# A tiled, pipelined closing phase for the last graph, with new stage orders for the opening and last phases

A Trainium2 kernel in raw Bass, reviewed for correctness before it was run.

## The reference

~~~python
import numpy as np
import jax
import jax.numpy as jnp
def _softmax(x, axis=-1):
    return jax.nn.softmax(x, axis=axis)
def _gelu(x):
    return jax.nn.gelu(x, approximate=True)
def _silu(x):
    return jax.nn.silu(x)
def _sigmoid(x):
    return jax.nn.sigmoid(x)
def _layernorm(x, axis=-1, eps=1e-05):
    m = jnp.mean(x, axis=axis, keepdims=True)
    v = jnp.var(x, axis=axis, keepdims=True)
    return (x - m) / jnp.sqrt(v + eps)
def _scatter_add(tgt, idx, src, axis=0):
    return tgt.at[idx].add(src)
def _segment_sum(src, seg, n):
    return jax.ops.segment_sum(src, seg, n)
kernel_name = 'mk_adj_seq_d2_adj_r2_b2ab8b'
def setup_inputs(seed: int=0):
    np.random.seed(seed)
    _w = jnp.asarray
    def _rec_inputs():
        import jax
        import jax.numpy as jnp
        _gk = jax.random.key(seed)
        x = 7.22e-05 + 1 * jax.random.normal(jax.random.fold_in(_gk, 1), (16, 512, 256), jnp.float32)
        _w = (1.0 + jnp.arange(512, dtype=jnp.float32)) ** (-0.5)
        _w = _w / _w.mean()
        _pij = jnp.clip(0.03125 * _w[:, None] * _w[None, :], 0.0, 1.0)
        _a = jax.random.uniform(jax.random.fold_in(_gk, 2), (16, 512, 512)) < _pij
        _af = _a.astype(jnp.float32)
        adj = _af
        return (x, adj)
    x, adj = _rec_inputs()
    def _L0_gnn_setup():
        import jax, jax.numpy as jnp
        import numpy as np
        import math
        EMBED = 256
        DFF = 256
        B, N = (8, 1024)
        key = jax.random.key(seed)
        ks = jax.random.split(key, 8)
        node_fts = jax.random.normal(ks[0], (B, N, EMBED), dtype=jnp.float32)
        rel_edges = jax.random.randint(ks[1], (B, N, N), 0, 2).astype(jnp.float32)
        s = 1.0 / math.sqrt(EMBED)
        Wq = jax.random.normal(ks[2], (EMBED, DFF), dtype=jnp.float32) * s
        bq = jnp.zeros((DFF,), dtype=jnp.float32)
        Wk = jax.random.normal(ks[3], (EMBED, DFF), dtype=jnp.float32) * s
        bk = jnp.zeros((DFF,), dtype=jnp.float32)
        Wc = jax.random.normal(ks[4], (EMBED, EMBED), dtype=jnp.float32) * s
        gamma = jnp.ones((EMBED,), dtype=jnp.float32)
        beta = jnp.zeros((EMBED,), dtype=jnp.float32)
        return {'node_fts': node_fts, 'rel_edges': rel_edges, 'Wq': Wq, 'bq': bq, 'Wk': Wk, 'bk': bk, 'Wc': Wc, 'gamma': gamma, 'beta': beta}
    _L0_gnn_all = _L0_gnn_setup()
    _L0_gnn_in = {k: v for k, v in _L0_gnn_all.items() if k in ('Wq', 'bq', 'Wk', 'bk', 'Wc', 'gamma', 'beta')}
    del _L0_gnn_all
    def _L1_gnn_setup():
        import jax, jax.numpy as jnp
        import numpy as np
        B, N, D, H = (8, 512, 256, 8)
        DK = D // H
        LN_EPS = 1e-05
        ADJ_MIN = 1e-08
        def _layer_norm(x, gamma, beta):
            mu = jnp.mean(x, axis=-1, keepdims=True)
            var = jnp.mean(jnp.square(x - mu), axis=-1, keepdims=True)
            return (x - mu) * jax.lax.rsqrt(var + LN_EPS) * gamma + beta
        key = jax.random.key(seed)
        ks = jax.random.split(key, 12)
        x = jax.random.normal(ks[0], (B, N, D), dtype=jnp.float32)
        adj = jax.random.uniform(ks[1], (B, N, N), dtype=jnp.float32)
        adj = adj / jnp.sum(adj, axis=-1, keepdims=True)
        s = 1.0 / np.sqrt(D)
        Wq = jax.random.normal(ks[2], (D, D), dtype=jnp.float32) * s
        bq = jnp.zeros((D,), dtype=jnp.float32)
        Wk = jax.random.normal(ks[3], (D, D), dtype=jnp.float32) * s
        bk = jnp.zeros((D,), dtype=jnp.float32)
        Wv = jax.random.normal(ks[4], (D, D), dtype=jnp.float32) * s
        bv = jnp.zeros((D,), dtype=jnp.float32)
        Wo = jax.random.normal(ks[5], (D, D), dtype=jnp.float32) * s
        bo = jnp.zeros((D,), dtype=jnp.float32)
        gamma = jnp.ones((D,), dtype=jnp.float32)
        beta = jnp.zeros((D,), dtype=jnp.float32)
        return {'x': x, 'adj': adj, 'Wq': Wq, 'bq': bq, 'Wk': Wk, 'bk': bk, 'Wv': Wv, 'bv': bv, 'Wo': Wo, 'bo': bo, 'gamma': gamma, 'beta': beta}
    _L1_gnn_all = _L1_gnn_setup()
    _L1_gnn_in = {k: v for k, v in _L1_gnn_all.items() if k in ('Wq', 'bq', 'Wk', 'bk', 'Wv', 'bv', 'Wo', 'bo', 'gamma', 'beta')}
    del _L1_gnn_all
    return {'x': x, 'adj': adj, 'L0_gnn_Wq': _L0_gnn_in['Wq'], 'L0_gnn_bq': _L0_gnn_in['bq'], 'L0_gnn_Wk': _L0_gnn_in['Wk'], 'L0_gnn_bk': _L0_gnn_in['bk'], 'L0_gnn_Wc': _L0_gnn_in['Wc'], 'L0_gnn_gamma': _L0_gnn_in['gamma'], 'L0_gnn_beta': _L0_gnn_in['beta'], 'L1_gnn_Wq': _L1_gnn_in['Wq'], 'L1_gnn_bq': _L1_gnn_in['bq'], 'L1_gnn_Wk': _L1_gnn_in['Wk'], 'L1_gnn_bk': _L1_gnn_in['bk'], 'L1_gnn_Wv': _L1_gnn_in['Wv'], 'L1_gnn_bv': _L1_gnn_in['bv'], 'L1_gnn_Wo': _L1_gnn_in['Wo'], 'L1_gnn_bo': _L1_gnn_in['bo'], 'L1_gnn_gamma': _L1_gnn_in['gamma'], 'L1_gnn_beta': _L1_gnn_in['beta']}
def reference(x, adj, L0_gnn_Wq, L0_gnn_bq, L0_gnn_Wk, L0_gnn_bk, L0_gnn_Wc, L0_gnn_gamma, L0_gnn_beta, L1_gnn_Wq, L1_gnn_bq, L1_gnn_Wk, L1_gnn_bk, L1_gnn_Wv, L1_gnn_bv, L1_gnn_Wo, L1_gnn_bo, L1_gnn_gamma, L1_gnn_beta):
    import jax
    import jax.numpy as jnp
    def _L0_gnn_ref(node_fts, rel_edges, Wq, bq, Wk, bk, Wc, gamma, beta):
        import jax, jax.numpy as jnp
        import numpy as np
        import math
        EMBED = 256
        DFF = 256
        B, N = (8, 1024)
        denom = math.sqrt(DFF)
        q = node_fts @ Wq + bq
        k = node_fts @ Wk + bk
        scores = jnp.einsum('bod,bid->boi', q, k) / denom
        mask = rel_edges == 0
        scores = jnp.where(mask, -1e+18, scores)
        attn = jax.nn.softmax(scores, axis=2)
        attn = jnp.where(mask, 0.0, attn)
        ctx = jnp.einsum('boi,bie->boe', attn, node_fts) @ Wc
        x = node_fts + ctx
        mu = jnp.mean(x, axis=-1, keepdims=True)
        var = jnp.mean(jnp.square(x - mu), axis=-1, keepdims=True)
        out = (x - mu) * jax.lax.rsqrt(var + 1e-05) * gamma + beta
        return out
    def _L1_gnn_ref(x, adj, Wq, bq, Wk, bk, Wv, bv, Wo, bo, gamma, beta):
        import jax, jax.numpy as jnp
        import numpy as np
        B, N, D, H = (8, 512, 256, 8)
        DK = D // H
        LN_EPS = 1e-05
        ADJ_MIN = 1e-08
        def _layer_norm(x, gamma, beta):
            mu = jnp.mean(x, axis=-1, keepdims=True)
            var = jnp.mean(jnp.square(x - mu), axis=-1, keepdims=True)
            return (x - mu) * jax.lax.rsqrt(var + LN_EPS) * gamma + beta
        b, n, d = x.shape
        q = (x @ Wq.T + bq).reshape(b, n, H, DK).transpose(0, 2, 1, 3)
        k = (x @ Wk.T + bk).reshape(b, n, H, DK).transpose(0, 2, 1, 3)
        v = (x @ Wv.T + bv).reshape(b, n, H, DK).transpose(0, 2, 1, 3)
        logits = jnp.einsum('bhqd,bhkd->bhqk', q, k) / np.sqrt(DK)
        logits = logits + jnp.log(jnp.clip(adj, ADJ_MIN, None))[:, None, :, :]
        attn = jax.nn.softmax(logits, axis=-1)
        out = jnp.einsum('bhqk,bhkd->bhqd', attn, v)
        out = out.transpose(0, 2, 1, 3).reshape(b, n, d)
        out = out @ Wo.T + bo
        return _layer_norm(x + out, gamma, beta)
    x = _L0_gnn_ref(x, adj, L0_gnn_Wq, L0_gnn_bq, L0_gnn_Wk, L0_gnn_bk, L0_gnn_Wc, L0_gnn_gamma, L0_gnn_beta)
    x = _L1_gnn_ref(x, adj, L1_gnn_Wq, L1_gnn_bq, L1_gnn_Wk, L1_gnn_bk, L1_gnn_Wv, L1_gnn_bv, L1_gnn_Wo, L1_gnn_bo, L1_gnn_gamma, L1_gnn_beta)
    return x
_drawn_inputs = setup_inputs
def setup_inputs(seed=0):
    import zlib
    import numpy as np
    out = dict(_drawn_inputs(seed))
    spreads = {'L0_gnn_bq': (0.0, 0.1),
     'L0_gnn_bk': (0.0, 0.1),
     'L0_gnn_gamma': (1.0, 0.2),
     'L0_gnn_beta': (0.0, 0.1),
     'L1_gnn_bq': (0.0, 0.1),
     'L1_gnn_bk': (0.0, 0.1),
     'L1_gnn_bv': (0.0, 0.1),
     'L1_gnn_bo': (0.0, 0.1),
     'L1_gnn_gamma': (1.0, 0.2),
     'L1_gnn_beta': (0.0, 0.1)}
    factors = {}
    for name, (base, spread) in spreads.items():
        noise = np.random.default_rng([zlib.crc32(name.encode()), seed]).standard_normal(out[name].shape)
        drawn = base * np.exp(spread * noise) if base else spread * noise
        out[name] = jnp.asarray(drawn.astype(out[name].dtype))
    for name, factor in factors.items():
        out[name] = (out[name] * factor).astype(out[name].dtype)
    return out
~~~

## The kernel before

This version passed the check below.

Parts that the change does not touch are left out, as marked.

~~~python
from contextlib import ExitStack
import concourse.bass as bass
from concourse import mybir
F32 = mybir.dt.float32
F32R = mybir.dt.float32r
BF16 = mybir.dt.bfloat16
ALU = mybir.AluOpType
ACT = mybir.ActivationFunctionType
AX = mybir.AxisListType
P = 128
HEADS = 8
QUADS_PER_GRAPH = 8
PER_GROUP = 4
GROUPS = HEADS // PER_GROUP
MASKED = -1e18
MAX_FLOOR = -1e17
ADJ_MIN = 1e-8
WEIGHT_BUFFERS = 3
LN_EPS = 1e-5
TINY = 1e-30
DMA = 16
class Phase:
    def __init__(self, t, i, j):
        self.t, self.i, self.j = t, i, j
        self.tail, self.back, self.front = (n is not None for n in (t, i, j))
        self.kind = ("steady" if self.front else "last") if self.back else ("first" if self.front else "end")
FIRST = [
    ("split", 0), ("split", 1), ("prepare", 3), ("bias",), ("q0", 0), ("q0", 1), ("u", 0), ("u", 1), ("u", 2), ("max0", 0),
    ("skip_front",), ("max0", 1), ("max0", 2), ("max0", 3), ("u", 3), ("floor",), ("shift0",),
    ("scores0", 0), ("scores0", 1), ("prepare", 0), ("scores0", 2), ("scores0", 3), ("prepare", 1),
    ("context0", 0), ("context0", 1), ("context0", 2), ("context0", 3), ("stats0",), ("norm0",),
    ("transpose", 0), ("transpose", 1), ("prepare", 2), ("q1", 0), ("k1", 0), ("max1", 0, 0),
    ("max1", 0, 1), ("max1", 0, 2), ("max1", 0, 3), ("q1", 1), ("max1", 0, 4), ("v", 0), ("max1", 0, 5),
    ("clip",), ("max1", 0, 6), ("max1", 0, 7), ("max1", 0, 8), ("max1", 0, 9), ("max1", 0, 10),
    ("max1", 0, 11), ("max1", 0, 12), ("k1", 1), ("max1", 0, 13), ("max1", 0, 14), ("max1", 0, 15),
    ("v", 1), ("mrow1", 0),
]
SCHEDULE = [
    ("reciprocal", 1, 0), ("skip_back",), ("split", 0), ("split", 1), ("max1", 1, 0), ("reciprocal", 1, 1),
    ("max1", 1, 1), ("q0", 0), ("q0", 1), ("scores1", 0, 0), ("bias",), ("u", 0), ("reciprocal", 1, 2),
    ("scores1", 0, 1), ("u", 1), ("scores1", 1, 0), ("reciprocal", 1, 3), ("u", 2), ("max0", 0),
    ("normalise", 1), ("scores1", 1, 1), ("max0", 1), ("u", 3), ("high_output", 1), ("max0", 2),
    ("scores1", 2, 0), ("low_output", 1), ("max0", 3), ("max1", 1, 2), ("max1", 1, 3), ("scores1", 2, 1),
    ("floor",), ("project",), ("skip_back",), ("max1", 1, 4), ("max1", 1, 5), ("shift0",), ("max1", 1, 6),
    ("stats1",), ("max1", 1, 7), ("values1", 0), ("values1", 1), ("max1", 1, 8), ("max1", 1, 9),
    ("denominators1", 0), ("scores0", 0), ("scores0", 1), ("skip_back",), ("output",), ("scores0", 2),
    ("scores1", 3, 0), ("scores0", 3), ("norm1",), ("max1", 1, 10), ("residual",), ("max1", 1, 11),
    ("max1", 1, 12), ("denominators1", 1), ("denominators1", 2), ("max1", 1, 13), ("max1", 1, 14),
    ("max1", 1, 15), ("context0", 0), ("scores1", 3, 1), ("mrow1", 1), ("context0", 1), ("context0", 2),
    ("scores1", 4, 0), ("values1", 2), ("scores1", 4, 1), ("mask", 4, 0), ("context0", 3),
    ("scores1", 5, 0), ("denominators1", 3), ("sums_w", 0), ("stats0",), ("norm0",), ("reciprocal", 0, 0),
    ("values1", 3), ("denominators1", 4), ("reciprocal", 0, 1), ("scores1", 5, 1), ("sums_v", 0),
    ("transpose", 0), ("mask", 5, 0), ("scores1", 6, 0), ("values1", 4), ("transpose", 1),
    ("scores1", 6, 1), ("skip_front",), ("values1", 5), ("reciprocal", 0, 2), ("reciprocal", 0, 3),
    ("q1", 0), ("k1", 0), ("normalise", 0), ("scores1", 7, 0), ("denominators1", 5), ("max1", 0, 0),
    ("max1", 0, 1), ("max1", 0, 2), ("scores1", 7, 1), ("q1", 1), ("high_output", 0), ("max1", 0, 3),
    ("max1", 0, 4), ("max1", 0, 5), ("denominators1", 6), ("clip",), ("values1", 6), ("max1", 0, 6),
    ("max1", 0, 7), ("k1", 1), ("max1", 0, 8), ("denominators1", 7), ("max1", 0, 9), ("max1", 0, 10),
    ("values1", 7), ("max1", 0, 11), ("max1", 0, 12), ("max1", 0, 13), ("v", 0), ("max1", 0, 14),
    ("sums_w", 1), ("max1", 0, 15), ("low_output", 0), ("v", 1), ("mrow1", 0), ("sums_v", 1),
]
LAST = [
    ("max1", 1, 0), ("reciprocal", 1, 0), ("reciprocal", 1, 1), ("reciprocal", 1, 2), ("scores1", 0, 0),
    ("scores1", 0, 1), ("high_output", 1), ("reciprocal", 1, 3), ("max1", 1, 1), ("max1", 1, 2),
    ("normalise", 1), ("mask", 0, 1), ("max1", 1, 3), ("scores1", 1, 0), ("max1", 1, 4), ("max1", 1, 5),
    ("scores1", 1, 1), ("scores1", 2, 0), ("low_output", 1), ("max1", 1, 6), ("max1", 1, 7), ("max1", 1, 8),
    ("max1", 1, 9), ("scores1", 2, 1), ("project",), ("scores1", 3, 0), ("stats1",), ("denominators1", 0),
    ("max1", 1, 10), ("denominators1", 1), ("norm1",), ("values1", 0), ("max1", 1, 11), ("max1", 1, 12),
    ("denominators1", 2), ("max1", 1, 13), ("output",), ("max1", 1, 14), ("scores1", 3, 1), ("values1", 1),
    ("values1", 2), ("max1", 1, 15), ("mask", 3, 0), ("residual",), ("mrow1", 1), ("scores1", 4, 0),
    ("scores1", 4, 1), ("scores1", 5, 0), ("mask", 3, 1), ("values1", 3), ("scores1", 5, 1), ("mask", 4, 0),
    ("mask", 4, 1), ("mask", 5, 0), ("denominators1", 3), ("sums_v", 0), ("sums_w", 0), ("scores1", 6, 0),
    ("reciprocal", 0, 0), ("values1", 4), ("reciprocal", 0, 1), ("denominators1", 4), ("scores1", 6, 1),
    ("values1", 5), ("scores1", 7, 0), ("mask", 6, 0), ("denominators1", 5), ("reciprocal", 0, 2),
    ("scores1", 7, 1), ("values1", 6), ("reciprocal", 0, 3), ("mask", 7, 0), ("denominators1", 6),
    ("high_output", 0), ("denominators1", 7), ("mask", 7, 1), ("values1", 7), ("normalise", 0),
    ("sums_v", 1), ("sums_w", 1), ("low_output", 0),
]
ORDERS = {"first": FIRST, "steady": SCHEDULE, "last": LAST, "end": SCHEDULE}
def dve_masks(kind):
    return [s[1:] for s in ORDERS[kind] if s[0] == "mask"]
def masks(ph, by_dve, quad):
    n = sum(1 for q, _ in dve_masks(ph.kind) if q <= quad)
    return n if by_dve else 2 * quad + 2 - n
def masks_before(ph, by_dve):
    n = len(dve_masks("steady"))
    return ph.i * (n if by_dve else 2 * QUADS_PER_GRAPH - n)
MISC_BANKS = 4
MISC_DRAIN = {
    "q0": "dve", "u": "act", "max0": "dve", "scores0": "act",
    "context0": "dve", "transpose": "dve", "q1": "dve", "k1": "dve", "v": "act", "max1": "dve",
    "mrow1": "dve",
    "skip_back": None, "skip_front": None,
}
BACK = ("residual", "mask", "scores1", "values1", "denominators1", "sums_v", "sums_w",
        "reciprocal", "normalise", "high_output", "low_output", "skip_back")
TAIL = ("project", "stats1", "norm1", "output")
SPLIT = ("q0", "transpose", "q1", "k1")
def is_back(stage):
    return stage[0] in BACK or stage[:2] in (("max1", 1), ("mrow1", 1))
def is_tail(stage):
    return stage[0] in TAIL or stage[:2] in (("reciprocal", GROUPS - 1), ("normalise", GROUPS - 1), ("high_output", GROUPS - 1), ("low_output", GROUPS - 1))
def stages(ph):
    def present(stage):
        if stage[0] == "prepare":
            return True
        return ph.tail if is_tail(stage) else ph.back if is_back(stage) else ph.front
    return [s for s in ORDERS[ph.kind] if present(s)]
class MiscBanks:
# ... lines 110 to 147 left out
COLS = ("L0_gnn_bq", "L0_gnn_bk", "L1_gnn_bq", "L1_gnn_bk", "L1_gnn_bv", "L0_gnn_gamma", "L0_gnn_beta")
ROWS = ("L0_gnn_gamma", "L0_gnn_beta", "L1_gnn_bo", "L1_gnn_gamma", "L1_gnn_beta")
def two_layer_graph_attention(nc, x, x_t, adj_t, wq0, wk0, wc0, wq1_t, wk1_t, wv1_t, wo1_t,
                              channel_cols, channel_rows, out):
    B, N, D = x.shape
    T = N // P
    C = D // P
    DK = D // HEADS
# ... lines 156 to 158 left out
    HI_HI, HI_LO, LO_HI, MROW = 0, DK, 2 * DK, 3 * DK
    STACK = 3 * DK + 1
    MAXIMA = PER_GROUP * T
    TILES = HEADS * T
    PAIRS = TILES // 2
    QUADS = GROUPS * T
    STACK_DMAS = 6 * PER_GROUP
    misc = MiscBanks(B)
    with ExitStack() as ctx:
        def sb(name, shape, dt=F32):
            return ctx.enter_context(nc.sbuf_tensor(name, shape, dt))
        def ps(name, shape):
            return ctx.enter_context(nc.psum_tensor(name, shape, F32))
        def sem(name):
            return ctx.enter_context(nc.semaphore(name))
# ... lines 174 to 184 left out
        SCALED = range(3, 6)
# ... lines 186 to 190 left out
        X = sb("X", [P, T, D])
        XTH, XTL = (sb(n, [P, C, N], F32R) for n in ("XTH", "XTL"))
        ADJ = sb("ADJ", [P, T, N])
        ABSENT = sb("ABSENT", [P, T, N], BF16)
        absent = sb("absent", [P, 1])
        Q0H, Q0L = (sb(n, [P, C, N], F32R) for n in ("Q0H", "Q0L"))
        U = sb("U", [P, T, 1 + D + 2])
        bounds0 = sb("bounds0", [P, T, 2])
        MAXIMUM, FLOOR = 0, 1
# ... lines 200 to 203 left out
        XT = P0[:, 0:C, :]
# ... lines 205 to 211 left out
        XNH, XNL = (sb(n, [P, C, N], F32R) for n in ("XNH", "XNL"))
# ... lines 213 to 215 left out
        QS = sb("QS", [STACK, HEADS, N], F32R)
        KS = sb("KS", [STACK, HEADS, N], F32R)
        V = sb("V", [P, T, D])
        CLIP = sb("CLIP", [P, T, N])
        PR = [sb(f"PR{n}", [P, PER_GROUP, N]) for n in range(WEIGHT_BUFFERS)]
# ... lines 221 to 227 left out
        OTH, OTL = (sb(n, [P, C, N], F32R) for n in ("OTH", "OTL"))
# ... lines 229 to 234 left out
        WQT, WKT, BQ_WIDE = res[:, 0:C, :], res[:, C:2 * C, :], xn[:, 0:C, 0:P]
        MISC = [ps(f"misc{n}", [P, N]) for n in range(MISC_BANKS)]
        ST = [ps(f"scores{n}", [P, N]) for n in range(2)]
        PV = ps("values", [P, N])
        DEN = ps("denominators", [P, N])
        SPREAD_BANKS = [bank[:, D * half:D * (half + 1)] for bank in (ST[1], PV) for half in range(2)]
# ... lines 241 to 292 left out
        denominators_out = sem("denominators_out")
        normalised = sem("normalised")
        output_high = sem("output_high")
        output_low = sem("output_low")
        proj_filled = sem("proj_filled")
        z_added = sem("z_added")
        stats1_ready = sem("stats1_ready")
        rstd1_ready = sem("rstd1_ready")
        zn_ready = sem("zn_ready")
        res_ready = sem("res_ready")
        out_ready = sem("out_ready")
        out_stored = sem("out_stored")
        FOLDED_LOADS, FIRST_LOADS, REST_LOADS = 2, 1 + 1, 4 + 1
        CONSTS = 9
        block = ctx.enter_context(nc.Block())
        def misc_bank(ph, *stage):
            return MISC[misc.bank(ph, *stage)]
        def wait_drained(eng, ph, *stage):
            e = MISC_DRAIN[stage[0]]
            eng.wait_ge(misc_drained[e], misc.count(ph, e, *stage))
        def wait_filled(eng, ph, *stage):
            eng.wait_ge(misc_filled, misc.count(ph, "fill", *stage))
        def graph_of(ph, g):
            return ph.t if g == GROUPS - 1 else ph.i
        def mask_operands(quad, pair):
            w = PR[quad % WEIGHT_BUFFERS][:, 2 * pair:2 * pair + 2, :]
            return w, CLIP[:, quad % T, :].unsqueeze(1).broadcast_to([P, 2, N])
        def run(eng, step):
# ... lines 321 to 325 left out
            step(Phase(B - 1, None, None))
        def follow(ph, do):
            for stage, *where in stages(ph):
                if stage in do:
                    do[stage](ph, *where)
        @block.sync
        def _(sp):
            def load_stacks(g, heads=range(PER_GROUP)):
                for h in heads:
                    part = slice(DK * h, DK * (h + 1))
                    for stack, parts in ((QS, (Q1H, Q1H, Q1L)), (KS, (K1H, K1L, K1H))):
                        for row, src in zip((HI_HI, HI_LO, LO_HI), parts):
                            sp.dma_start(stack[row:row + DK, PER_GROUP * g + h, :].bitcast(F32),
                                         src[part, g, :].bitcast(F32)).then_inc(stack_loaded[g], DMA)
            def load_mrow(g):
                row = QS[MROW:STACK, PER_GROUP * g:PER_GROUP * (g + 1), :].bitcast(F32)
                sp.dma_start(row.rearrange("o h (t q) -> o (h t) q", q=P),
                             nm1[g][:].bitcast(F32)).then_inc(mrow_loaded[g], DMA)
            def load_xt(j):
                sp.dma_start(XT, x_t[j].rearrange("(c p) n -> p c n", p=P)).then_inc(xt_loaded, DMA)
            def load_x(j):
                sp.dma_start(X[:], x[j].rearrange("(t p) e -> p t e", p=P)).then_inc(x_loaded, DMA)
            def load_adj(j):
                sp.dma_start(ADJ[:], adj_t[j].rearrange("(t p) q -> p t q", p=P)).then_inc(adj_loaded, DMA)
            def load_second_mrow(ph):
                wait_drained(sp, ph, "mrow1", 1)
                load_mrow(1)
            def store(i):
                sp.wait_ge(out_ready, i + 1)
                sp.dma_start(out[i].rearrange("(t p) e -> p t e", p=P), z[:]).then_inc(out_stored, DMA)
            def finish_front(ph):
                i, j = ph.i, ph.j
                sp.wait_ge(misc_drained["dve"], misc.count_before(ph, "k1", 0))
                if ph.front:
                    load_xt(j)
                load_stacks(0, range(PER_GROUP // 2))
                if ph.front:
                    sp.wait_ge(adj_clipped, i + 1)
                    load_adj(j)
                load_stacks(0, range(PER_GROUP // 2, PER_GROUP))
                sp.wait_ge(misc_drained["dve"], misc.count_before(ph, "mrow1", 0))
                load_mrow(0)
                load_stacks(1)
                if ph.front:
                    load_x(j)
            for w, src in zip(raw_weights[:2], (wq0, wk0)):
                sp.dma_start(w, src.rearrange("(c p) e -> p c e", p=P)).then_inc(folded_loaded, DMA)
            sp.dma_start(cols[:], channel_cols).then_inc(first_loaded, DMA)
            load_xt(0)
            sp.dma_start(raw_weights[RAW_C0], wc0.rearrange("(c p) e -> p c e", p=P)).then_inc(first_loaded, DMA)
            load_adj(0)
            for w, src in zip(raw_weights[3:], (wq1_t, wk1_t, wv1_t, wo1_t)):
                sp.dma_start(w, src.rearrange("(c p) e -> p c e", p=P)).then_inc(rest_loaded, DMA)
            sp.dma_start(rows, channel_rows).then_inc(rest_loaded, DMA)
            load_x(0)
            first = Phase(None, 0, 1)
            finish_front(first)
            load_second_mrow(first)
            with sp.Fori(1, B - 1) as i:
                ph = Phase(i - 1, i, i + 1)
                finish_front(ph)
                store(i - 1)
                load_second_mrow(ph)
            last = Phase(B - 2, B - 1, None)
            finish_front(last)
            store(B - 2)
            load_second_mrow(last)
            store(B - 1)
            sp.wait_ge(out_stored, B * DMA + 1)
        @block.tensor
        def _(pe):
            def fill(ph, *stage):
                before = misc.before(ph, *stage)
                if before is not None:
                    pe.wait_ge(misc_drained[before[0]], before[1])
                return misc_bank(ph, *stage)
            pe.wait_ge(ident_ready, 1)
            pe.wait_ge(folded_loaded, FOLDED_LOADS * DMA)
            for bank, raw in ((MISC[0], raw_weights[RAW_Q0]), (MISC[1], raw_weights[RAW_K0])):
                for e in range(C):
                    for c in range(C):
# ... lines 407 to 415 left out
            fold.then_inc(weights_folded, 1)
            pe.wait_ge(first_loaded, FIRST_LOADS * DMA)
            pe.wait_ge(bias_widened, C)
            pe.wait_ge(consts_set, CONSTS)
# ... lines 420 to 425 left out
            for e in range(C):
                mm = pe.matmul(MISC[3][:, 2 * C:2 * C + 1], BQ_WIDE[:, e, :], cols[:, BK0, e:e + 1],
                               start=(e == 0), stop=(e == C - 1))
            mm.then_inc(biases_folded, 1)
            def prepare(ph, part):
                if part == 0:
                    pe.wait_ge(rest_loaded, REST_LOADS * DMA)
                    for n, w in enumerate(raw_weights[m] for m in SCALED):
                        for c in range(C):
# ... lines 435 to 484 left out
            X_PARTS, XN_PARTS = (XTH, XTL), (XNH, XNL)
# ... lines 486 to 549 left out
            def scores1(ph, quad, pair):
# ... lines 551 to 554 left out
                for n in range(2):
# ... lines 556 to 559 left out
                    pe.matmul(ST[n][:], KS[:, h, P * k:P * (k + 1)], QS[:, h, :],
                              start=True, stop=True).then_inc(scores_filled, 1)
            def sums1(ph, quad, bank, first):
                g, k = divmod(quad, T)
                if quad == 0 and ph.tail:
# ... lines 565 to 572 left out
                if quad > 0 and k == 0:
                    pe.wait_ge(values_out if bank is PV else denominators_out, ph.i * GROUPS + g)
                for h in range(PER_GROUP):
                    c = DK * (PER_GROUP * g + h)
# ... lines 577 to 580 left out
            def values_first(ph, quad):
                order = ORDERS[ph.kind]
                return order.index(("values1", quad)) < order.index(("denominators1", quad))
            def values1(ph, quad):
                sums1(ph, quad, PV, values_first(ph, quad)).then_inc(values_summed, 1)
            def denominators1(ph, quad):
                sums1(ph, quad, DEN, not values_first(ph, quad)).then_inc(denominators_summed, 1)
            def project_out(ph):
                terms = products(Wo1, (OTH, OTL))
                pe.wait_ge(output_high, ph.t * GROUPS + GROUPS)
                for t in range(T):
                    bank = (PV, DEN)[t // 2]
                    for n, (w, s, k) in enumerate(terms):
                        if t == 0 and s is OTL:
                            pe.wait_ge(output_low, ph.t * GROUPS + k + 1)
                        mm = pe.matmul(bank[:, D * (t % 2):D * (t % 2 + 1)], s[:, k, P * t:P * (t + 1)],
                                       w[:, k, :], start=(n == 0), stop=(n == len(terms) - 1))
                    if t % 2:
                        mm.then_inc(proj_filled, 1)
            do = {
                "prepare": prepare, "q0": q0,
                "u": context_rows, "max0": max0, "scores0": scores0, "context0": context0,
                "transpose": transpose, "q1": q1,
                "k1": lambda ph, c: project(ph, "k1", c, Wk1, XN_PARTS),
                "v": lambda ph, n: project_rows(ph, "v", n, Wv1, XN_PARTS),
                "max1": max1, "mrow1": mrow1, "scores1": scores1, "values1": values1,
                "denominators1": denominators1, "project": project_out,
            }
            run(pe, lambda ph: follow(ph, do))
        @block.scalar
        def _(act):
            def weight_high_part(raw):
                act.copy(split_weights[raw - 1][0][:], raw_weights[raw]).then_inc(weight_high, 1)
            def prepare(ph, part):
                if part == 3:
                    folded_high()
                elif part == 1:
# ... lines 618 to 622 left out
                    for n, bank in enumerate(SPREAD_BANKS):
                        act.copy(spread[:, n, :], bank).then_inc(spread_ready, 1)
            act.wait_ge(weights_turned, 2)
            act.copy(WKT, MISC[1][:].rearrange("p (e i) -> p e i", e=C)).then_inc(turned_out["act"], 1)
            def folded_high():
                act.wait_ge(weights_folded, 1)
                act.copy(A0[0][:], MISC[2][:].rearrange("p (c e) -> p c e", c=C)).then_inc(weight_high, 1)
                act.wait_ge(biases_folded, 1)
                act.copy(Wc0[0][:, :, D:D + 1], MISC[3][:, 0:C].unsqueeze(2))
                act.copy(Wc0[0][:, :, 0:D], raw_weights[RAW_C0]).then_inc(weight_high, 1)
            def split(ph, c):
                if c == 0:
                    act.wait_ge(xt_loaded, ph.j * DMA + DMA)
                act.copy(XTH[:, c, :], XT[:, c, :]).then_inc(xt_high, 1)
            def hi(ph, stage, c, dst, bias):
                if stage == "q0" and c == 0 and ph.kind == "first":
                    act.wait_ge(query_bias_ready, 1)
                wait_filled(act, ph, stage, c)
                act.activation(dst[:, c, :], misc_bank(ph, stage, c)[:], ACT.Identity,
                               bias=cols[:, bias, c:c + 1]).then_inc(hi_written, 1)
            def rows_out(ph, stage, n, dst):
                wait_filled(act, ph, stage, n)
# ... lines 645 to 647 left out
            def context_rows(ph, t):
                wait_filled(act, ph, "u", t)
                act.copy(U[:, t, 1:1 + D + 2], misc_bank(ph, "u", t)[:, 0:D + 2]).then_inc(misc_drained["act"], 1)
            def floor(ph):
                wait_drained(act, ph, "u", T - 1)
                act.activation(bounds0[:, :, FLOOR], U[:, :, 1 + D], ACT.Identity,
                               bias=floor_bias[:, 0:1]).then_inc(floor0_ready, 1)
            def shift0(ph):
                act.wait_ge(nm0_ready, ph.j + 1)
                for t in range(T):
                    act.activation(NM0[:, t, :], ident[:], ACT.Identity, scale=nm0[:, t:t + 1]).then_inc(nm0_spread, 1)
            def exp0(ph, k):
                wait_filled(act, ph, "scores0", k)
                act.activation(P0[:, k, :], misc_bank(ph, "scores0", k)[:], ACT.Exp,
                               scale=SCALE0).then_inc(misc_drained["act"], 1)
# ... lines 663 to 671 left out
            def copy_values(ph, g):
                act.wait_ge(values_summed, ph.i * QUADS + (g + 1) * T)
                if g > 0 or ph.tail:
                    act.wait_ge(output_low, ph.i * GROUPS + g)
                act.copy(sums_v[:], PV[:]).then_inc(values_out, 1)
            def copy_denominators(ph, g):
                act.wait_ge(denominators_summed, ph.i * QUADS + (g + 1) * T)
                if g > 0 or ph.tail:
                    act.wait_ge(normalised, ph.i * GROUPS + g)
                act.copy(sums_w[:], DEN[:]).then_inc(denominators_out, 1)
            def high_output(ph, g):
                act.wait_ge(normalised, graph_of(ph, g) * GROUPS + g + 1)
                act.copy(OTH[:, g, :], sums_v[:]).then_inc(output_high, 1)
            def xn_high(ph, c):
                wait_filled(act, ph, "transpose", c)
                act.copy(XNH[:, c, :], misc_bank(ph, "transpose", c)[:]).then_inc(hi_written, 1)
            do = {
                "prepare": prepare, "split": split,
                "q0": lambda ph, c: hi(ph, "q0", c, Q0H, BQ0),
                "u": context_rows, "floor": floor, "shift0": shift0,
                "scores0": exp0, "transpose": xn_high,
                "q1": lambda ph, c: hi(ph, "q1", c, Q1H, BQ1),
                "k1": lambda ph, c: hi(ph, "k1", c, K1H, BK1),
                "v": lambda ph, n: rows_out(ph, "v", n, V),
                "scores1": exp1, "sums_v": copy_values, "sums_w": copy_denominators,
                "high_output": high_output,
            }
            run(act, lambda ph: follow(ph, do))
        @block.vector
        def _(dve):
            FRONT_STEPS = 2 * T
            BACK_STEPS = GROUPS * T
            dve.memset(ones[:], 1.0).then_inc(consts_set, 1)
            dve.memset(ones_r[:].bitcast(F32), 1.0).then_inc(consts_set, 1)
            for part in Wc0:
                dve.memset(part[:, :, D + 1:D + 2].bitcast(F32), 0.0).then_inc(consts_set, 1)
            dve.memset(minus_half[:], -0.5).then_inc(consts_set, 1)
            dve.memset(eps[:], LN_EPS).then_inc(consts_set, 1)
            dve.memset(U[:, :, 0:1], 1.0).then_inc(consts_set, 1)
            dve.memset(bv_wide, 0.0).then_inc(consts_set, 1)
            dve.wait_ge(ident_ready, 1)
            dve.tensor_scalar(masked_bf[:], ident[:], MASKED, None, ALU.mult).then_inc(ident_ready, 1)
            dve.wait_ge(weights_turned, 1)
            dve.tensor_copy(WQT, MISC[0][:].rearrange("p (e i) -> p e i", e=C)).then_inc(turned_out["dve"], 1)
            dve.wait_ge(first_loaded, FIRST_LOADS * DMA)
            dve.wait_ge(consts_set, CONSTS)
            for e in range(C):
                dve.tensor_scalar(BQ_WIDE[:, e, :], ones[:], cols[:, BQ0, e:e + 1], None, ALU.mult).then_inc(bias_widened, 1)
            def weight_low_part(raw):
                high, low = split_weights[raw - 1]
# ... lines 722 to 724 left out
            def folded_low():
                dve.wait_ge(weight_high, 1)
                dve.tensor_tensor(A0[1][:], MISC[2][:].rearrange("p (c e) -> p c e", c=C), A0[0][:].bitcast(F32),
                                  ALU.subtract).then_inc(weight_low, 1)
                dve.wait_ge(weight_high, 2)
                dve.tensor_copy(cols[:, BQ0, :], MISC[3][:, C:2 * C]).then_inc(query_bias_ready, 1)
                dve.tensor_scalar(floor_bias[:], MISC[3][:, 2 * C:2 * C + 1], MAX_FLOOR, None, ALU.subtract)
                dve.tensor_tensor(Wc0[1][:, :, D:D + 1], MISC[3][:, 0:C].unsqueeze(2),
                                  Wc0[0][:, :, D:D + 1].bitcast(F32), ALU.subtract)
                dve.tensor_tensor(Wc0[1][:, :, 0:D], raw_weights[RAW_C0], Wc0[0][:, :, 0:D].bitcast(F32),
                                  ALU.subtract).then_inc(weight_low, 1)
            def prepare(ph, part):
                if part == 3:
                    folded_low()
# ... lines 739 to 816 left out
            def stats0(ph):
                dve.wait_ge(stats_step, ph.j * T + T)
                dve.memset(scratch[:], 0.0)
                for t in range(T):
                    dve.bn_aggr(mv0[:, t, :], st0[:, t, :]).then_inc(stats0_ready, 1)
            def norm0(ph):
                dve.wait_ge(rstd0_ready, ph.j + 1)
                if ph.back:
                    dve.wait_ge(res_ready, ph.i + 1)
                for t in range(T):
                    dve.tensor_scalar(xn[:, t, :], X[:, t, :], mv0[:, t, 0:1], rstd0[:, t:t + 1],
                                      ALU.subtract, ALU.mult).then_inc(xn_ready, 1)
            def reciprocal(ph, g, part):
                if part == 0:
                    dve.wait_ge(denominators_out, graph_of(ph, g) * GROUPS + g + 1)
                q = slice(P * part, P * (part + 1))
                dve.reciprocal(sums_w[:, q], sums_w[:, q]).then_inc(back_step, 1)
            def normalise(ph, g):
                dve.wait_ge(back_step, graph_of(ph, g) * BACK_STEPS + (g + 1) * T)
                dve.wait_ge(values_out, graph_of(ph, g) * GROUPS + g + 1)
                dve.tensor_tensor(sums_v[:], sums_v[:], sums_w[:], ALU.mult).then_inc(normalised, 1)
            def low_output(ph, g):
                dve.wait_ge(output_high, graph_of(ph, g) * GROUPS + g + 1)
                dve.tensor_tensor(OTL[:, g, :], sums_v[:], OTH[:, g, :].bitcast(F32),
                                  ALU.subtract).then_inc(output_low, 1)
            def add_residual(ph):
                dve.wait_ge(res_ready, ph.t + 1)
                dve.wait_ge(out_stored, ph.t * DMA + 1)
                for n, bank in enumerate((PV, DEN)):
                    dve.wait_ge(proj_filled, ph.t * 2 + n + 1)
                    dve.tensor_tensor(z[:, 2 * n:2 * n + 2, :], bank[:].rearrange("p (t e) -> p t e", t=2),
                                      res[:, 2 * n:2 * n + 2, :], ALU.add).then_inc(z_added, 1)
            def stats1(ph):
                dve.wait_ge(z_added, ph.t * 2 + 2)
                for t in range(T):
                    dve.bn_stats(st1[:, t, :], z[:, t, :]).then_inc(tail_step, 1)
                dve.wait_ge(tail_step, ph.t * T + T)
                dve.memset(scratch[:], 0.0)
                for t in range(T):
                    dve.bn_aggr(mv1[:, t, :], st1[:, t, :]).then_inc(stats1_ready, 1)
            def norm1(ph):
                dve.wait_ge(rstd1_ready, ph.t + 1)
                for t in range(T):
                    dve.tensor_scalar(z[:, t, :], z[:, t, :], mv1[:, t, 0:1], rstd1[:, t:t + 1],
                                      ALU.subtract, ALU.mult).then_inc(zn_ready, 1)
            do = {
                "prepare": prepare, "split": split, "clip": clip, "bias": bias,
                "q0": lambda ph, c: lo(ph, "q0", c, Q0L, Q0H, BQ0),
                "mask": mask, "max0": max0, "shift0": shift0, "context0": context0,
                "stats0": stats0, "norm0": norm0, "stats1": stats1,
                "transpose": xn_low,
                "q1": lambda ph, c: lo(ph, "q1", c, Q1L, Q1H, BQ1),
                "k1": lambda ph, c: lo(ph, "k1", c, K1L, K1H, BK1),
                "max1": max1, "mrow1": mrow1, "reciprocal": reciprocal, "normalise": normalise, "low_output": low_output,
                "project": add_residual,
                "norm1": norm1,
            }
            run(dve, lambda ph: follow(ph, do))
        @block.gpsimd
        def _(pool):
            POOL_STEPS0 = 1
            POOL_STEPS1 = 2
            pool.memset(z[:, 0, 0:1], 0.0).then_inc(out_stored, 1)
            pool.memset(ident[:], 0.0).then_inc(ident_zeroed, 1)
            pool.wait_ge(ident_zeroed, 1)
            pool.affine_select(out=ident[:], in_=ident[:], compare_op=ALU.not_equal, fill=1.0, base=0,
                               pattern=[[-1, P]], channel_multiplier=1).then_inc(ident_ready, 1)
            pool.wait_ge(ident_ready, 1)
            pool.memset(KS[MROW:STACK, :, :].bitcast(F32), 1.0).then_inc(consts_set, 1)
            pool.wait_ge(consts_set, CONSTS)
            def prepare(ph, part):
                if part == 2:
                    pool.wait_ge(spread_ready, 4)
            def all_rows(n):
                return spread[:, n, :].unsqueeze(1).broadcast_to([P, T, D])
            def residual(ph):
                pool.wait_ge(xn_ready, ph.i * T + T)
                pool.tensor_tensor(res[:], xn[:], all_rows(S_G0), ALU.mult).then_inc(res_step, 1)
                pool.wait_ge(res_step, ph.i + 1)
                pool.tensor_tensor(res[:], res[:], all_rows(S_RES), ALU.add).then_inc(res_ready, 1)
            def rstd(var, ve, dst, step_sem, before, done):
                pool.tensor_tensor(ve[:], var, eps[:], ALU.add).then_inc(step_sem, 1)
                pool.wait_ge(step_sem, before + 1)
                pool.tensor_tensor(dst[:], ve[:], minus_half[:], ALU.pow).then_inc(done, 1)
            def mask(ph, quad, pair):
                if (quad, pair) in dve_masks(ph.kind):
                    return
                if quad == 0 and pair == 0:
                    pool.wait_ge(adj_clipped, ph.i + 1)
                pool.wait_ge(exp_done, ph.i * TILES + PER_GROUP * quad + 2 * pair + 2)
                w, clipped = mask_operands(quad, pair)
                pool.tensor_tensor(w, w, clipped, ALU.mult).then_inc(masked_pool, 1)
            def rstd0_of(ph):
                pool.wait_ge(stats0_ready, ph.j * T + T)
                rstd(mv0[:, :, 1], ve0, rstd0, pool_step0, ph.j * POOL_STEPS0, rstd0_ready)
                pool.wait_ge(xn_ready, ph.j * T + T)
            def rstd1_of(ph):
                pool.wait_ge(stats1_ready, ph.t * T + T)
                rstd(mv1[:, :, 1], ve1, rstd1, pool_step1, ph.t * POOL_STEPS1, rstd1_ready)
                pool.wait_ge(zn_ready, ph.t * T + T)
            def output(ph):
                pool.wait_ge(zn_ready, ph.t * T + T)
                pool.tensor_tensor(z[:], z[:], all_rows(S_G1), ALU.mult).then_inc(pool_step1, 1)
                pool.wait_ge(pool_step1, ph.t * POOL_STEPS1 + 2)
                pool.tensor_tensor(z[:], z[:], all_rows(S_B1), ALU.add).then_inc(out_ready, 1)
            do = {"prepare": prepare, "residual": residual, "scores1": mask, "stats0": rstd0_of,
                  "stats1": rstd1_of, "output": output}
            run(pool, lambda ph: follow(ph, do))
def kernel(**inputs):
    import numpy as np
    import concourse.bacc as bacc
    from concourse.bass_utils import run_bass_kernel_spmd
    nc = bacc.Bacc("TRN2", target_bir_lowering=False, num_devices=1)
    arrays, args = {}, []
    def give(name, a):
        a = np.ascontiguousarray(a)
        arrays[name] = a
        args.append(nc.dram_tensor(name, a.shape, mybir.dt.from_np(a.dtype), kind="ExternalInput").ap())
# ... lines 935 to 945 left out
    args.append(nc.dram_tensor("out", x.shape, mybir.dt.from_np(x.dtype), kind="ExternalOutput").ap())
# ... lines 947 to 950 left out
~~~

## The change

The final graph's group-1 tail used to run as whole-tensor steps under the steady order. It now runs under its own `END` order in four 128-row tiles, so that normalisation, the high/low split, projection, residual add, statistics and layer norm overlap across engines. Each tile projects into its own `MISC` bank. The affine layer norm becomes two fused `scalar_tensor_tensor` instructions on the vector engine, and the output leaves in two half stores. `FIRST` and `LAST` are also re-ordered, and more mask multiplies move to the vector engine in `LAST`, to shorten the fill and the drain of the pipeline.

~~~diff
--- before.py
+++ after.py
@@ -24,17 +24,16 @@
         self.t, self.i, self.j = t, i, j
         self.tail, self.back, self.front = (n is not None for n in (t, i, j))
         self.kind = ("steady" if self.front else "last") if self.back else ("first" if self.front else "end")
 FIRST = [
-    ("split", 0), ("split", 1), ("prepare", 3), ("bias",), ("q0", 0), ("q0", 1), ("u", 0), ("u", 1), ("u", 2), ("max0", 0),
-    ("skip_front",), ("max0", 1), ("max0", 2), ("max0", 3), ("u", 3), ("floor",), ("shift0",),
-    ("scores0", 0), ("scores0", 1), ("prepare", 0), ("scores0", 2), ("scores0", 3), ("prepare", 1),
-    ("context0", 0), ("context0", 1), ("context0", 2), ("context0", 3), ("stats0",), ("norm0",),
-    ("transpose", 0), ("transpose", 1), ("prepare", 2), ("q1", 0), ("k1", 0), ("max1", 0, 0),
-    ("max1", 0, 1), ("max1", 0, 2), ("max1", 0, 3), ("q1", 1), ("max1", 0, 4), ("v", 0), ("max1", 0, 5),
-    ("clip",), ("max1", 0, 6), ("max1", 0, 7), ("max1", 0, 8), ("max1", 0, 9), ("max1", 0, 10),
-    ("max1", 0, 11), ("max1", 0, 12), ("k1", 1), ("max1", 0, 13), ("max1", 0, 14), ("max1", 0, 15),
-    ("v", 1), ("mrow1", 0),
+    ("split", 0), ("split", 1), ("prepare", 3), ("q0", 0), ("bias",), ("q0", 1), ("u", 0), ("clip",), ("u", 1), ("u", 2),
+    ("max0", 0), ("max0", 1), ("u", 3), ("max0", 2), ("floor",), ("max0", 3), ("shift0",), ("scores0", 0),
+    ("scores0", 1), ("prepare", 0), ("scores0", 2), ("scores0", 3), ("prepare", 1), ("context0", 0),
+    ("context0", 1), ("context0", 2), ("context0", 3), ("stats0",), ("norm0",), ("transpose", 0),
+    ("transpose", 1), ("q1", 0), ("k1", 0), ("max1", 0, 0), ("skip_front",), ("max1", 0, 1), ("max1", 0, 2),
+    ("max1", 0, 3), ("max1", 0, 4), ("max1", 0, 5), ("max1", 0, 6), ("q1", 1), ("max1", 0, 7),
+    ("prepare", 2), ("max1", 0, 8), ("max1", 0, 9), ("max1", 0, 10), ("max1", 0, 11), ("max1", 0, 12),
+    ("max1", 0, 13), ("v", 0), ("v", 1), ("max1", 0, 14), ("max1", 0, 15), ("k1", 1), ("mrow1", 0),
 ]
 SCHEDULE = [
     ("reciprocal", 1, 0), ("skip_back",), ("split", 0), ("split", 1), ("max1", 1, 0), ("reciprocal", 1, 1),
     ("max1", 1, 1), ("q0", 0), ("q0", 1), ("scores1", 0, 0), ("bias",), ("u", 0), ("reciprocal", 1, 2),
@@ -59,25 +58,30 @@
     ("values1", 7), ("max1", 0, 11), ("max1", 0, 12), ("max1", 0, 13), ("v", 0), ("max1", 0, 14),
     ("sums_w", 1), ("max1", 0, 15), ("low_output", 0), ("v", 1), ("mrow1", 0), ("sums_v", 1),
 ]
 LAST = [
-    ("max1", 1, 0), ("reciprocal", 1, 0), ("reciprocal", 1, 1), ("reciprocal", 1, 2), ("scores1", 0, 0),
-    ("scores1", 0, 1), ("high_output", 1), ("reciprocal", 1, 3), ("max1", 1, 1), ("max1", 1, 2),
-    ("normalise", 1), ("mask", 0, 1), ("max1", 1, 3), ("scores1", 1, 0), ("max1", 1, 4), ("max1", 1, 5),
-    ("scores1", 1, 1), ("scores1", 2, 0), ("low_output", 1), ("max1", 1, 6), ("max1", 1, 7), ("max1", 1, 8),
-    ("max1", 1, 9), ("scores1", 2, 1), ("project",), ("scores1", 3, 0), ("stats1",), ("denominators1", 0),
-    ("max1", 1, 10), ("denominators1", 1), ("norm1",), ("values1", 0), ("max1", 1, 11), ("max1", 1, 12),
-    ("denominators1", 2), ("max1", 1, 13), ("output",), ("max1", 1, 14), ("scores1", 3, 1), ("values1", 1),
-    ("values1", 2), ("max1", 1, 15), ("mask", 3, 0), ("residual",), ("mrow1", 1), ("scores1", 4, 0),
-    ("scores1", 4, 1), ("scores1", 5, 0), ("mask", 3, 1), ("values1", 3), ("scores1", 5, 1), ("mask", 4, 0),
-    ("mask", 4, 1), ("mask", 5, 0), ("denominators1", 3), ("sums_v", 0), ("sums_w", 0), ("scores1", 6, 0),
-    ("reciprocal", 0, 0), ("values1", 4), ("reciprocal", 0, 1), ("denominators1", 4), ("scores1", 6, 1),
-    ("values1", 5), ("scores1", 7, 0), ("mask", 6, 0), ("denominators1", 5), ("reciprocal", 0, 2),
-    ("scores1", 7, 1), ("values1", 6), ("reciprocal", 0, 3), ("mask", 7, 0), ("denominators1", 6),
-    ("high_output", 0), ("denominators1", 7), ("mask", 7, 1), ("values1", 7), ("normalise", 0),
-    ("sums_v", 1), ("sums_w", 1), ("low_output", 0),
+    ("reciprocal", 1, 0), ("reciprocal", 1, 1), ("reciprocal", 1, 2), ("reciprocal", 1, 3),
+    ("scores1", 0, 0), ("normalise", 1), ("mask", 0, 0), ("max1", 1, 0), ("max1", 1, 1), ("scores1", 0, 1),
+    ("max1", 1, 2), ("low_output", 1), ("scores1", 1, 0), ("high_output", 1), ("max1", 1, 3),
+    ("scores1", 1, 1), ("max1", 1, 4), ("max1", 1, 5), ("max1", 1, 6), ("scores1", 2, 0), ("project",),
+    ("scores1", 2, 1), ("stats1",), ("max1", 1, 7), ("max1", 1, 8), ("values1", 0), ("scores1", 3, 0),
+    ("output",), ("max1", 1, 9), ("mask", 2, 0), ("norm1",), ("max1", 1, 10), ("max1", 1, 11),
+    ("denominators1", 0), ("residual",), ("mask", 3, 0), ("max1", 1, 12), ("max1", 1, 13), ("values1", 1),
+    ("values1", 2), ("denominators1", 1), ("scores1", 3, 1), ("max1", 1, 14), ("max1", 1, 15), ("mrow1", 1),
+    ("denominators1", 2), ("scores1", 4, 0), ("denominators1", 3), ("mask", 3, 1), ("scores1", 4, 1),
+    ("scores1", 5, 0), ("sums_w", 0), ("scores1", 5, 1), ("values1", 3), ("mask", 4, 0), ("sums_v", 0),
+    ("mask", 4, 1), ("reciprocal", 0, 0), ("scores1", 6, 0), ("denominators1", 4), ("reciprocal", 0, 1),
+    ("values1", 4), ("scores1", 6, 1), ("scores1", 7, 0), ("scores1", 7, 1), ("reciprocal", 0, 2),
+    ("values1", 5), ("mask", 5, 1), ("mask", 6, 0), ("mask", 6, 1), ("denominators1", 5),
+    ("denominators1", 6), ("mask", 7, 0), ("high_output", 0), ("values1", 6), ("reciprocal", 0, 3),
+    ("denominators1", 7), ("normalise", 0), ("values1", 7), ("low_output", 0), ("sums_w", 1), ("sums_v", 1),
 ]
-ORDERS = {"first": FIRST, "steady": SCHEDULE, "last": LAST, "end": SCHEDULE}
+END = [
+    ("part", 0), ("part", 1), ("low", 0), ("part", 2), ("low", 1), ("part", 3), ("low", 2), ("sum", 0),
+    ("low", 3), ("sum", 1), ("sum", 2), ("sum", 3), ("centre", 0), ("centre", 1), ("centre", 2),
+    ("centre", 3), ("finish", 0), ("finish", 1), ("finish", 2), ("finish", 3),
+]
+ORDERS = {"first": FIRST, "steady": SCHEDULE, "last": LAST, "end": END}
 def dve_masks(kind):
     return [s[1:] for s in ORDERS[kind] if s[0] == "mask"]
 def masks(ph, by_dve, quad):
     n = sum(1 for q, _ in dve_masks(ph.kind) if q <= quad)
@@ -93,9 +97,9 @@
     "skip_back": None, "skip_front": None,
 }
 BACK = ("residual", "mask", "scores1", "values1", "denominators1", "sums_v", "sums_w",
         "reciprocal", "normalise", "high_output", "low_output", "skip_back")
-TAIL = ("project", "stats1", "norm1", "output")
+TAIL = ("project", "stats1", "norm1", "output", "part", "low", "sum", "centre", "finish")
 SPLIT = ("q0", "transpose", "q1", "k1")
 def is_back(stage):
     return stage[0] in BACK or stage[:2] in (("max1", 1), ("mrow1", 1))
 def is_tail(stage):
@@ -301,8 +305,20 @@
         zn_ready = sem("zn_ready")
         res_ready = sem("res_ready")
         out_ready = sem("out_ready")
         out_stored = sem("out_stored")
+        part_inverted = sem("part_inverted")
+        part_normalised = sem("part_normalised")
+        part_high = sem("part_high")
+        part_low = sem("part_low")
+        tile_projected = sem("tile_projected")
+        tile_added = sem("tile_added")
+        tile_stats_step = sem("tile_stats_step")
+        tile_stats_ready = sem("tile_stats_ready")
+        pair_variance = sem("pair_variance")
+        pair_rstd = sem("pair_rstd")
+        tile_centred = sem("tile_centred")
+        tile_ready = sem("tile_ready")
         FOLDED_LOADS, FIRST_LOADS, REST_LOADS = 2, 1 + 1, 4 + 1
         CONSTS = 9
         block = ctx.enter_context(nc.Block())
         def misc_bank(ph, *stage):
@@ -389,10 +405,13 @@
             last = Phase(B - 2, B - 1, None)
             finish_front(last)
             store(B - 2)
             load_second_mrow(last)
-            store(B - 1)
-            sp.wait_ge(out_stored, B * DMA + 1)
+            for half in range(2):
+                sp.wait_ge(tile_ready, 2 * half + 2)
+                ts = slice(2 * half, 2 * half + 2)
+                sp.dma_start(out[B - 1].rearrange("(t p) e -> p t e", p=P)[:, ts, :], z[:, ts, :]).then_inc(out_stored, DMA)
+            sp.wait_ge(out_stored, (B + 1) * DMA + 1)
         @block.tensor
         def _(pe):
             def fill(ph, *stage):
                 before = misc.before(ph, *stage)
@@ -596,10 +615,19 @@
                         mm = pe.matmul(bank[:, D * (t % 2):D * (t % 2 + 1)], s[:, k, P * t:P * (t + 1)],
                                        w[:, k, :], start=(n == 0), stop=(n == len(terms) - 1))
                     if t % 2:
                         mm.then_inc(proj_filled, 1)
+            def project_tile(ph, t):
+                if t == 0:
+                    pe.wait_ge(output_low, ph.t * GROUPS + GROUPS - 1)
+                pe.wait_ge(part_low, t + 1)
+                terms = products(Wo1, (OTH, OTL))
+                for n, (w, s, k) in enumerate(terms):
+                    mm = pe.matmul(MISC[t][:, 0:D], s[:, k, P * t:P * (t + 1)],
+                                   w[:, k, :], start=(n == 0), stop=(n == len(terms) - 1))
+                mm.then_inc(tile_projected, 1)
             do = {
-                "prepare": prepare, "q0": q0,
+                "prepare": prepare, "q0": q0, "low": project_tile,
                 "u": context_rows, "max0": max0, "scores0": scores0, "context0": context0,
                 "transpose": transpose, "q1": q1,
                 "k1": lambda ph, c: project(ph, "k1", c, Wk1, XN_PARTS),
                 "v": lambda ph, n: project_rows(ph, "v", n, Wv1, XN_PARTS),
@@ -681,8 +709,12 @@
                 act.copy(sums_w[:], DEN[:]).then_inc(denominators_out, 1)
             def high_output(ph, g):
                 act.wait_ge(normalised, graph_of(ph, g) * GROUPS + g + 1)
                 act.copy(OTH[:, g, :], sums_v[:]).then_inc(output_high, 1)
+            def part_high_output(ph, t):
+                act.wait_ge(part_normalised, t + 1)
+                q = slice(P * t, P * (t + 1))
+                act.copy(OTH[:, GROUPS - 1, q], sums_v[:, q]).then_inc(part_high, 1)
             def xn_high(ph, c):
                 wait_filled(act, ph, "transpose", c)
                 act.copy(XNH[:, c, :], misc_bank(ph, "transpose", c)[:]).then_inc(hi_written, 1)
             do = {
@@ -693,9 +725,9 @@
                 "q1": lambda ph, c: hi(ph, "q1", c, Q1H, BQ1),
                 "k1": lambda ph, c: hi(ph, "k1", c, K1H, BK1),
                 "v": lambda ph, n: rows_out(ph, "v", n, V),
                 "scores1": exp1, "sums_v": copy_values, "sums_w": copy_denominators,
-                "high_output": high_output,
+                "high_output": high_output, "part": part_high_output,
             }
             run(act, lambda ph: follow(ph, do))
         @block.vector
         def _(dve):
@@ -858,9 +890,45 @@
                 dve.wait_ge(rstd1_ready, ph.t + 1)
                 for t in range(T):
                     dve.tensor_scalar(z[:, t, :], z[:, t, :], mv1[:, t, 0:1], rstd1[:, t:t + 1],
                                       ALU.subtract, ALU.mult).then_inc(zn_ready, 1)
+            def invert_and_normalise(ph, t):
+                if t == 0:
+                    dve.wait_ge(denominators_out, ph.t * GROUPS + GROUPS)
+                q = slice(P * t, P * (t + 1))
+                dve.reciprocal(sums_w[:, q], sums_w[:, q]).then_inc(part_inverted, 1)
+                if t == 0:
+                    dve.wait_ge(values_out, ph.t * GROUPS + GROUPS)
+                dve.wait_ge(part_inverted, t + 1)
+                dve.tensor_tensor(sums_v[:, q], sums_v[:, q], sums_w[:, q], ALU.mult).then_inc(part_normalised, 1)
+            def part_low_output(ph, t):
+                dve.wait_ge(part_high, t + 1)
+                q = slice(P * t, P * (t + 1))
+                dve.tensor_tensor(OTL[:, GROUPS - 1, q], sums_v[:, q], OTH[:, GROUPS - 1, q].bitcast(F32),
+                                  ALU.subtract).then_inc(part_low, 1)
+            def add_and_measure(ph, t):
+                if t == 0:
+                    dve.wait_ge(res_ready, ph.t + 1)
+                    dve.wait_ge(out_stored, ph.t * DMA + 1)
+                dve.wait_ge(tile_projected, t + 1)
+                dve.tensor_tensor(z[:, t, :], MISC[t][:, 0:D], res[:, t, :],
+                                  ALU.add).then_inc(tile_added, 1)
+                dve.wait_ge(tile_added, t + 1)
+                dve.bn_stats(st1[:, t, :], z[:, t, :]).then_inc(tile_stats_step, 1)
+                dve.wait_ge(tile_stats_step, t + 1)
+                dve.memset(scratch[:], 0.0)
+                dve.bn_aggr(mv1[:, t, :], st1[:, t, :]).then_inc(tile_stats_ready, 1)
+            def centre(ph, t):
+                dve.wait_ge(tile_stats_ready, t + 1)
+                dve.scalar_tensor_tensor(out=z[:, t, :], in0=z[:, t, :], scalar=mv1[:, t, 0:1], in1=spread[:, S_G1, :],
+                                         op0=ALU.subtract, op1=ALU.mult).then_inc(tile_centred, 1)
+            def finish(ph, t):
+                dve.wait_ge(pair_rstd, t // 2 + 1)
+                dve.wait_ge(tile_centred, t + 1)
+                dve.scalar_tensor_tensor(out=z[:, t, :], in0=z[:, t, :], scalar=rstd1[:, t:t + 1], in1=spread[:, S_B1, :],
+                                         op0=ALU.mult, op1=ALU.add).then_inc(tile_ready, 1)
             do = {
+                "part": invert_and_normalise, "low": part_low_output, "sum": add_and_measure, "centre": centre, "finish": finish,
                 "prepare": prepare, "split": split, "clip": clip, "bias": bias,
                 "q0": lambda ph, c: lo(ph, "q0", c, Q0L, Q0H, BQ0),
                 "mask": mask, "max0": max0, "shift0": shift0, "context0": context0,
                 "stats0": stats0, "norm0": norm0, "stats1": stats1,
@@ -918,9 +986,16 @@
                 pool.wait_ge(zn_ready, ph.t * T + T)
                 pool.tensor_tensor(z[:], z[:], all_rows(S_G1), ALU.mult).then_inc(pool_step1, 1)
                 pool.wait_ge(pool_step1, ph.t * POOL_STEPS1 + 2)
                 pool.tensor_tensor(z[:], z[:], all_rows(S_B1), ALU.add).then_inc(out_ready, 1)
-            do = {"prepare": prepare, "residual": residual, "scores1": mask, "stats0": rstd0_of,
+            def rstd_of_pair(ph, t):
+                if t % 2:
+                    ts = slice(t - 1, t + 1)
+                    pool.wait_ge(tile_stats_ready, t + 1)
+                    pool.tensor_tensor(ve1[:, ts], mv1[:, ts, 1], eps[:, ts], ALU.add).then_inc(pair_variance, 1)
+                    pool.wait_ge(pair_variance, t // 2 + 1)
+                    pool.tensor_tensor(rstd1[:, ts], ve1[:, ts], minus_half[:, ts], ALU.pow).then_inc(pair_rstd, 1)
+            do = {"sum": rstd_of_pair, "prepare": prepare, "residual": residual, "scores1": mask, "stats0": rstd0_of,
                   "stats1": rstd1_of, "output": output}
             run(pool, lambda ph: follow(ph, do))
 def kernel(**inputs):
     import numpy as np
~~~

## The check

The check is the build for the chip, then a run in the instruction-level simulator with its race detector on. The run must end, and the outputs must be finite and agree with the reference within bounds. The ways it can end:

A. it passes
B. a data race: two accesses to the same memory (SBUF, PSUM or DRAM) that nothing orders, a PSUM bank conflict among them
C. a semaphore race: a wait that different increments can meet, or an increment or clear that is not ordered with a wait and can change what the wait sees
D. deadlock or hang: instructions wait on each other for ever, whether the build finds the cycle, the simulator stops, or the run times out
E. NaN or inf turns up in an output or on the way
F. wrong values: finite, but they differ from the reference by more than the check allows
G. a read of memory that was never written or still holds another tile's data, or an access out of bounds
H. the build refuses the kernel: no space, an operand or instruction that the hardware rules do not allow, or a check of the builder such as low-precision accumulation
I. the chip stops the program with an error

## The review, before the run

**PSUM in the closing phase.** `project_tile` writes `MISC[t][:, 0:D]` with no `misc_drained` wait.
- The previous users are `max1 1,*` and `mrow1 1` in `LAST`, all drained by the vector engine.
- PE first waits `output_low >= 15*2+1 = 31`, which is graph 15's `low_output 0`. On the vector engine that comes after `mrow1 1`, so the drains are covered.
- This relies on a later increment vouching for earlier instructions of the same engine. The passing version already relies on it: the un-incremented `Wc0[0][:, :, D:D + 1]` copy is followed by one with `weight_high`.
- The four tiles use four banks, each opened by `start=(n == 0)`, so no accumulation groups share a bank.

**`sums_w`, `sums_v`, `OTH`, `OTL`.**
- Tile 0 waits `denominators_out` and `values_out` at 32, the last copies.
- The in-place reciprocal is followed by a `part_inverted` wait. The Trainium skill ("VectorE: DVE Perf Modes") says a same-engine read after write needs one.
- The chain `part_normalised` → ACT copy → `part_high` → subtraction → `part_low` → PE orders every slice.
- Graph 14's projection read `OTH`/`OTL` earlier in PE order than `values1 7`, whose `values_summed` leads to `values_out`. The overwrite is therefore safe.

**`z` and the stores.**
- `add_and_measure` waits `out_stored >= 15*16+1 = 241`: fifteen stores plus the Pool memset's 1.
- The halves wait `tile_ready` at 2 and 4 and read disjoint tiles.
- The final wait is 17*16+1 = 273, met only when both halves have landed.

**Statistics.**
- `tile_added`, `tile_stats_step`, `tile_stats_ready` and `tile_centred` each reach t+1 before use.
- Pool's pair waits are 2 and 4 on `tile_stats_ready`, then 1 and 2 on `pair_variance`. `finish` waits `t // 2 + 1`.
- Earlier readers of `rstd1` are covered by Pool's `zn_ready` wait in `LAST`.
- `spread` reaches the vector engine through Pool's `spread_ready` wait and then `res_ready >= 16`.
- The arithmetic is ((z − mean)·gamma)·rstd + beta, equal to the old form.

**END order.** `sum 0` precedes `low 3` on the vector engine but needs only `tile_projected >= 1`, which follows `low 0`. There is no cycle.

**LAST order.**
- All stages are present, and scores, sums, maxima and masks are monotone.
- `scores1 3,0` precedes `denominators1 0` on PE. Only ACT's write into `PR[0]` can need that sum, and PE reaches it without needing that exponential.
- `mask 3,0` waits for that exponential after `max1 11`, by which point PE can reach `denominators1 0`.
- `scores1 4,0` needs the second maxima row, loaded by SP after `store(14)`. That needs `output`, then `norm1`, and both come earlier.
- `low_output 1` is listed before `high_output 1`, but they run on different engines and ACT reaches its copy independently.
- Pool mask counts follow from the list: four through quad 4 and six in all.

**Skipped CLIP wait.** `mask 0,0` now belongs to the vector engine, so Pool returns before `pool.wait_ge(adj_clipped, ph.i + 1)` in `LAST`.
- Pool's `mask 0,1` still waits `exp_done`. That follows PE's scores, the `mrow_loaded` DMA, SP's wait on `mrow1 0`, and so the vector engine's earlier `clip`.
- The access remains ordered transitively.

**FIRST order.**
- There are 43 misc stages plus one skip, 44 in total, so the rotation of four banks is kept.
- `bias` still precedes `clip`, so `ADJ` is not reloaded too early.
- `k1 1` precedes `mrow1 0`, as `load_stacks(1)` needs. `u 3` precedes `floor`.
- `prepare 2` now follows `q1 0`, `k1 0` and `q1 1`. The visible Pool part only waits for `spread`, used much later. The other engines' bodies are left out, so this cannot be fully closed; a low weight part computed there would hang `q1`. The early `clip` likewise assumes that no raw weight view lies in `CLIP`.

**Build rules.** Shapes include [128,256] tiles and [P,2] slices, everything is fp32, operands start at partition 0, and no SBUF is added. `scalar_tensor_tensor` gets a [P,1] scalar.

The least trusted place is the later `("prepare", 2)` in `FIRST`.

A 0.83, B 0.05, C 0.01, D 0.05, E 0.01, F 0.02, G 0.01, H 0.02, I 0.00

Forecast: A

## The result

The version passed the check. It also gave the right result on a Trainium2 chip.

## Which parts matter

Each of these was run through the same check:

- the change without its part at lines 600 to 601 (from `do = {`) of the kernel before: deadlocked ("DeadlockException: Deadlock detected! / simulate(): machine quiescent with 21 timeline(s) still parked — deadlock: /   core 0 I-267: parked on SemWait { wait: SyncWait { sync_type: semaphore, id: 179, ant_name: Some("tile_ready"), wait_mode: sem_ge_imm, wait_value: Some(2), wait_reg: None }, receive_overhead_ns: 0 }")
- the change without its part at lines 862 to 922 (from `do = {`) of the kernel before: deadlocked ("DeadlockException: Deadlock detected! / simulate(): machine quiescent with 44 timeline(s) still parked — deadlock: /   core 0 I-1901: parked on DeviceAcquire { device: Engine { engine: PE, component: WAIT_STAGE }, role: OTHER, parts: DeviceParts { mask: 65535, mode: 0 } }")

## Why

The version passed the simulator check with its race detector on, and gave the right result on a chip. Two runs with a part left out show two pieces that the closing phase cannot do without. The orderings below are read from the code.

**The runs with a part left out.**
- Without the part at lines 600 to 601, PE has no `"low"` entry, so `tile_projected` never rises. The vector engine runs `END` from `part 0` to `low 2`, then parks at `sum 0` on `dve.wait_ge(tile_projected, t + 1)`. `finish 0` and `finish 1` stand later in its order. SP's `sp.wait_ge(tile_ready, 2 * half + 2)` therefore needs increments behind a wait that nothing meets. The tool names this wait: `tile_ready`, value 2.
- Without the part at lines 862 to 922, the vector engine has no `END` work and Pool has no `rstd_of_pair`. PE's `low 0` passes `output_low` and reaches `pe.wait_ge(part_low, t + 1)`. ACT reaches `act.wait_ge(part_normalised, t + 1)`. Both increments belonged to the removed vector code. The tool reports an instruction waiting to acquire PE's wait stage, which fits, though that line names no semaphore.

**MISC banks.** `project_tile` writes `MISC[t]` without a `misc_drained` wait. The last users are `max1 1,*` and `mrow1 1` of `LAST`, drained by the vector engine.
- `part_low` comes from the same engine later in its order, so PE starts after those drains.
- The wait for `output_low >= 31` gives the same order but is not the only cover. ACT's last `copy_values` also waits for 31, and leads through `values_out`, `part_normalised`, `part_high` and `part_low` to PE.
- Dropping the `part_low` wait would let PE read `OTL` slices before they are written (not run).

**sums_w, sums_v, OTH, OTL.** Tile 0 waits for 15·2+2 = 32 on `denominators_out` and `values_out`. `dve.wait_ge(part_inverted, t + 1)` separates the in-place reciprocal from its reader. The Trainium skill ("VectorE: DVE Perf Modes") states that running on the same engine does not make such a read safe. Dropping that wait was not run.

**z and the stores.**
- `add_and_measure` waits for 15·16+1 = 241: fifteen stores plus Pool's memset. Neither half store can have been issued by then, because each needs `tile_ready`.
- The closing wait is 17·16+1 = 273, the exact total.
- If it had stayed at `B * DMA + 1` = 257, it could be met with increments of the half stores still to come (not run).

**Statistics.**
- Pool waits for `tile_stats_ready` at 2 and 4, `pair_variance` at 1 and 2, and `finish` waits for `t // 2 + 1`.
- `rstd1` is free because Pool waited for `zn_ready` in `LAST`.
- Pool's read of `mv1` is covered because the vector engine waited for `rstd1_ready`, which follows that read.

**LAST.**
- Ten masks are now on the vector engine and six on Pool, both in rising quad order, so `masks` still counts correctly.
- `mask 0,0` leaves Pool, and with it Pool's `adj_clipped` wait. `CLIP` stays ordered through the vector engine's drain of `mrow1 0`, SP's `load_mrow(0)`, PE's scores and `exp_done`.
- `mask 3,0` stands after `max1 11`, so PE can reach `denominators1 0`, which frees `PR[0]`.

**FIRST.** It keeps 43 bank stages and one skip, 44 in all, so the rotation of four banks ends where it did.

**Not settled.** No run removes a single wait or restores a single order. Apart from Pool's, the `prepare` part 2 bodies are wholly or partly in lines left out, and so are the placement of the raw weights and PE's `mrow_loaded` wait. The pass shows that the moved `("prepare", 2)` and the early `clip` do no harm, but not why.

## On a chip

The chip run was right, so nothing is known to be open for this version and these inputs. The Trainium skill ("PSUM — Partial Sum Buffer") says two engines collide when they touch one bank and quadrant at the same time; here the `tile_projected` and `part_low` waits order PE and the vector engine on each `MISC[t]` in the code.

## The review in hindsight

The forecast was right. What decided it was working each wait out as a number and naming its last increment: 31, 32, 241 and 273. The step on `CLIP` was as useful. The review saw that Pool "returns before `pool.wait_ge(adj_clipped, ph.i + 1)`" and then found the other path that orders the read.

Its least trusted place, the later `("prepare", 2)`, did no harm. The parts that could have closed it are left out above, and the review said so.

One small flaw is real. "everything is fp32" is too broad: `OTH` and `OTL` are declared `F32R`. What supports the build for those two is that the new tile code repeats the form of the accepted `low_output`, with `.bitcast(F32)` on the `OTH` operand.

The bank argument rested on `output_low >= 31`, and that was enough. `pe.wait_ge(part_low, t + 1)` gives the same order a second time, since its increment comes later on the same vector engine for every tile.

## What to carry to other kernels

When a whole-tensor tail is cut into tiles, list for every new semaphore the one instruction that increments it, and check that the engine's table contains that stage: both left-out parts ended in a deadlock for lack of an increment. Recount a shared DMA semaphore's closing wait when one store becomes two, and wait for the full total. When work moves between engines, look for a wait that sat in the branch now skipped and find what else orders that buffer. On the vector engine, keep a semaphore wait between a write and its reader even in one instruction stream.
